# A change to a kernel

A Trainium2 kernel in raw Bass. Each change is traced through the code before it is run; then its result is given, and at the end why.

## The inputs

The reference program's inputs, by name, type and shape:

~~~text
x: float32 [16, 512, 256]
adj: float32 [512, 512]
L0_gnn_Wq: float32 [256, 256]
L0_gnn_Wk: float32 [256, 256]
L0_gnn_Wv: float32 [256, 256]
L1_gnn_weight: float32 [256, 256]
L1_gnn_bias: float32 [256]
L2_gnn_w3_w: float32 [256, 512]
L2_gnn_w3_b: float32 [256]
L2_gnn_u3_w: float32 [256, 256]
L2_gnn_u3_b: float32 [256]
L2_gnn_w4_w: float32 [256, 512]
L2_gnn_w4_b: float32 [256]
L2_gnn_w5_w: float32 [256, 512]
L2_gnn_w5_b: float32 [256]
L2_gnn_u5_w: float32 [256, 256]
L2_gnn_u5_b: float32 [256]
L3_gnn_Wq: float32 [256, 256]
L3_gnn_bq: float32 [256]
L3_gnn_Wk: float32 [256, 256]
L3_gnn_bk: float32 [256]
L3_gnn_Wv: float32 [256, 256]
L3_gnn_bv: float32 [256]
L3_gnn_Wo: float32 [256, 256]
L3_gnn_bo: float32 [256]
~~~

## The kernel

This version passes the check below. Parts that the changes do not touch are left out, as marked.

~~~python
import numpy as np
from contextlib import ExitStack
import concourse.bass as bass
from concourse import mybir
F32 = mybir.dt.float32
F32R = mybir.dt.float32r
ALU = mybir.AluOpType
ACT = mybir.ActivationFunctionType
AX = mybir.AxisListType
P = 128
LANES = 2
STEPS = 3
HEADS = 8
EPS = 1e-5
NEG = 1.0e9
def gnn_stack(nc, x, adj, wq0, wk0, wv0, w1, b1, w3, bw3, u3, bu3, w4, bw4, w5, bw5, u5, bu5,
              wq, bq, wk, bk, wv, bv, wo, bo, out):
    B, N, D = x.shape
    NT = N // P
    DT = D // P
    ITERS = B // LANES
    HD = D // HEADS
    PAIRS = HEADS // 2
    HEADJOBS = LANES * HEADS
    QT = NT * HEADJOBS
    UNIT = 2 * DT * N
    LT = (NT - 1) * HEADJOBS
    RING = 3 * NT
    assert NT * D == DT * N and HD == 32 and N == 512 and D == 256
    xv = x.rearrange("(i l) (t p) d -> l i p t d", l=LANES, p=P)
    ov = out.rearrange("(i l) (t p) d -> l i p t d", l=LANES, p=P)
    with ExitStack() as ctx:
        def sb(name, shape, dt=F32):
            return ctx.enter_context(nc.sbuf_tensor(name, shape, dt))
        def sem(name):
            return ctx.enter_context(nc.semaphore(name))
        def sems(name, n=LANES):
            return [sem(f"{name}{k}") for k in range(n)]
# ... lines 39 to 42 left out
        W = {n: sb(f"W_{n}", [P, 2, DT, D], F32R) for n in wnames}
# ... lines 44 to 60 left out
        rstd = sb("rstd", [P, LANES, NT])
        rsd = sb("rsd", [P, LANES, NT])
        ssq = sb("ssq", [P, LANES, NT])
        rnorm = sb("rnorm", [P, LANES, NT])
        nmax = sb("nmax", [P, RING])
        esum = sb("esum", [P, RING])
        rsum = sb("rsum", [P, RING])
        fa = sb("fa", [P, RING * N])
        ra = sb("ra", [P, 11 * UNIT - N], F32R)
        pt_whole = sb("pt_whole", [P, N])
        def fview(word, a, b):
            return fa[:, word:word + a * b].rearrange("p (a b) -> p a b", a=a)
        def rview(unit, a, b, units=1):
            return ra[:, unit * UNIT:(unit + units) * UNIT].rearrange("p (s a b) -> p s a b", a=a, b=b)
        def f32(v):
            return v.bitcast(F32)
        H, L = 0, 1
        XNS = [rview(0, NT, D), rview(1, NT, D)]
        HTS = [rview(2, DT, N), rview(3, DT, N)]
        AB = [rview(4, DT, N), rview(5, DT, N)]
        UB = [rview(8, DT, N), rview(9, DT, N)]
        RELH = [ra[:, (2 + l) * UNIT:(3 + l) * UNIT].rearrange("p (a b) -> p a b", a=NT) for l in range(2)]
        RELL = [ra[:, (4 + l) * UNIT:(5 + l) * UNIT].rearrange("p (a b) -> p a b", a=NT) for l in range(2)]
        STK = rview(0, 2, N, units=2)
        SRC = [rview(2, 4, N, units=2), rview(4, 4, N, units=2)]
        VP = ra[:, 6 * UNIT:8 * UNIT].rearrange("p (a e c) -> p a e c", e=2, c=P)
        X3T = rview(8, DT, N)
        PT = ra[:, 9 * UNIT:].rearrange("p (s b) -> p s b", b=N)
        REL = [fview(0, NT, N), fview(NT * N, NT, N)]
        XS = [fview(0, NT, D), fview(NT * N, NT, D)]
        hT = [fview(0, DT, N), fview(DT * N, DT, N)]
        tr, tz, thv = [fview((2 + k) * DT * N, DT, N) for k in range(3)]
        SC = fview(0, RING, N)
        XIN = [fview(2 * NT * N + l * NT * D, NT, D) for l in range(LANES)]
        assert (HEADJOBS - 2) % 3 == 2
        ps = ctx.enter_context(nc.psum_tensor("ps", [P, 8, N], F32))
        def pair(b):
            return ps[:, b:b + 2, :]
        Y = (6, 4)
        QK = ((2, 3, 4, 5), (3, 2, 3, 2))
        QK_AFTER = {1: 0, 3: 1, 5: 2, 7: 3}
        def natural(b):
            return ps[:, b:b + 2, :].rearrange("p b (t d) -> p (b t) d", d=D)
        adj_in = sem("adj_loaded"); w0_in = sem("layer_0_weights_loaded"); w2_in = sem("layer_2_weights_loaded")
        w3_in = sem("other_weights_loaded"); c_dve = sem("dve_chain")
        VIA_PSUM = ["g0", "wv0", "w4", "wd", "w5", "u3", "u5"]
        WT_BANK = [4, 5, 6, 7, 0, 1, 2]
        DIRECT = ["w1", "wk", "wv", "wo", "wq"]
        s_act = sem("setup_act"); s_dve = sem("setup_dve"); s_pe = sem("setup_pe"); s_pool = sem("setup_pool")
        NW, ND = len(VIA_PSUM), len(DIRECT)
        adjT_ps, wt_ps, flag_ps, crow_ps = 0, NT, NT + NW, NT + NW + 1
        adjT_h, wt_h, lo_sum, wd_h = 0, NT, NT + NW, NT + NW + 1
        deg, adjT_l, w2_sum, wt_l = 0, 1, 1 + NT, 1 + NT + 4
        lo_flag, flag, bv_r, biases = [wt_l + NW + k for k in range(4)]
        consts, deg_r, wq_s, wd_l, mask_r, vp_zero = 0, 5, 6, 7, 7 + ND, 8 + ND
        x_in = sems("x_loaded"); out_done = sems("out_stored")
        xT_ps = sems("xT_ps"); xT_h = sems("xT_h"); xT_l = sems("xT_l")
        xs_h = sems("x_split_h"); xs_l = sems("x_split")
        y_ps = sems("y_ps"); y_h = sems("y_h"); y_l = sems("y_l")
        s_ps = sems("gram_ps"); rel_f = sems("rel_masked"); rel_h = sems("rel_h"); rel_l = sems("rel_l")
        sq_f = sems("rel_squared"); sq_s = sems("squares_summed"); ssq_ps = sems("ssq_ps")
        ssq_c = sems("ssq_copied"); rn_r = sems("rnorm_ready")
        u_ps = sems("u_ps"); u_h = sems("u_h"); u_l = sems("u_l"); o_ps = sems("o_ps")
        ln_v = sems("ln_var"); ln_r = sems("ln_rstd")
        x1s_f = sems("x1_scaled"); x1_r = sems("x1_ready"); x1s_h = sems("x1s_h"); x1s_l = sems("x1s_l"); xb_r = sems("x1_plus_bias")
        t_ps = sems("t_ps"); t_h = sems("t_h"); t_l = sems("t_l"); o1_ps = sems("o1_ps")
        x2_r = sems("x2_ready")
        hT_ps = sems("hT_ps"); hT_h = sems("hT_h")
        h_f = sems("h_ready"); hT_l = sems("hT_l")
        xn_h = sems("hn_h"); xn_l = sems("hn_l")
        tp_ps = sems("hn_ps")
        a_ps = sem("a_ps"); a_h = sem("a_h"); a_l = sem("a_l")
        r_ps = sem("r_ps"); r_t = sem("r_tanh"); z_ps = sem("z_ps"); z_t = sem("z_tanh")
        v_ps = sem("hv_ps"); v_t = sem("hv_tanh"); rh_l = sem("rh_l")
        x3_r = sems("x3_ready"); x3_ps = sems("x3T_ps"); x3_h = sems("x3T_h"); x3_l = sems("x3T_l")
        qk_ps = sems("qk_ps"); qk_h = sems("qk_h"); qk_l = sems("qk_l")
        vv_ps = sems("v_ps"); vv_h = sems("v_h"); vv_l = sems("v_l")
        stk = sems("stacked", 4)
        sc_ps = sem("score_ps"); ttr = sem("score_masked"); ex = sem("score_exp"); nrm = sem("prob_ready")
        rs_r = sem("row_sum_inverted")
        pt_ps = sem("probT_ps"); pt_h = sem("probT_h"); pt_l = sem("probT_l"); pv = sem("pv_done")
        ot_l = sem("ot_l")
        yo_ps = sems("attn_out_ps"); yo_r = sems("attn_out_read"); xc_r = sems("x3_plus_const")
        x4_r = sems("x4_ready")
        CHAIN = 48 + 8
        W3_LOADS = 4 + 8 + 7 + 2
        gates = {"dve": sem("dve_gate"), "pool": sem("pool_gate"), "sp": sem("sp_gate")}
        def settle(eng, who):
            eng.sem_inc(gates[who], 1)
# ... lines 150 to 158 left out
        def _(sp):
            def rows(ap):
                return ap.rearrange("(t p) d -> p t d", p=P)
# ... lines 162 to 182 left out
            with sp.Fori(0, ITERS) as it:
                for n in range(HEADJOBS):
                    l, h, slot = n // HEADS, n % HEADS, n % 4
                    if h % 4 == 0:
                        sp.wait_ge(qk_l[l], it * 4 + (h // 4 * 2 + 2))
                        settle(sp, "sp")
                    if n >= 4:
# ... lines 190 to 204 left out
        def _(gp):
# ... lines 206 to 214 left out
            def load_x(l, i, k):
                settle(gp, "pool")
                gp.dma_start(XIN[l], xv[l][i]).then_inc(x_in[l], 16)
            def split_x(l, k):
                gp.wait_ge(x_in[l], 16 * k + 16)
                settle(gp, "pool")
                nc.gpsimd.tensor_scalar(XNS[l][:, H], XIN[l], 1.0, 1.0, ALU.mult, ALU.mult).then_inc(xs_h[l], 1)
                gp.wait_ge(xs_h[l], k + 1)
                nc.gpsimd.tensor_tensor(XNS[l][:, L], XIN[l], f32(XNS[l][:, H]), ALU.subtract).then_inc(xs_l[l], 1)
# ... lines 224 to 230 left out
            for k, name in enumerate(DIRECT):
                gp.wait_ge(s_act, wd_h + k + 1)
                nc.gpsimd.tensor_tensor((Wo if name == "wo" else W[name])[:, L], direct[name],
                                        f32((Wo if name == "wo" else W[name])[:, H]), ALU.subtract).then_inc(s_pool, 1)
            gp.wait_ge(s_pool, wd_l + ND)
            gp.wait_ge(s_pe, crow_ps + 1)
# ... lines 237 to 239 left out
            with gp.Fori(0, ITERS) as it:
                def rstd_of(l, k):
                    gp.wait_ge(ln_v[l], it * 4 + (k + 1))
                    nc.gpsimd.tensor_tensor(rstd[:, l, :], veps[:, l, :], mhalf[:, 0:NT],
                                            ALU.pow).then_inc(ln_r[l], 1)
                def squares(l):
                    gp.wait_ge(sq_f[l], it + 1)
                    for t in range(1, NT):
                        nc.gpsimd.tensor_tensor(REL[l][:, 0], REL[l][:, 0], REL[l][:, t],
                                                ALU.add).then_inc(sq_s[l], 1)
                        if t < NT - 1:
                            gp.wait_ge(sq_s[l], it * (NT - 1) + t)
                def rnorm_of(l):
                    gp.wait_ge(ssq_c[l], it + 1)
                    nc.gpsimd.tensor_tensor(rnorm[:, l, :], ssq[:, l, :], mhalf[:, 0:NT],
                                            ALU.pow).then_inc(rn_r[l], 1)
                def add_row(l, row, signal):
                    for t in range(NT):
                        ins = nc.gpsimd.tensor_tensor(xn[:, l, t], xn[:, l, t], row[:, :], ALU.add)
                    ins.then_inc(signal[l], 1)
# ... lines 260 to 271 left out
                rstd_of(0, 2)
                for n in range(HEADJOBS):
                    for c in range(0, NT, 2):
                        gp.wait_ge(ex, it * QT + (n * NT + c + 2))
# ... lines 276 to 287 left out
                    if 2 <= n < 2 + NT:
                        if n == 2:
                            gp.wait_ge(x3_ps[0], it + 1)
                        nc.gpsimd.tensor_tensor(xn[:, 0, n - 2], xn[:, 0, n - 2], crow[:, :],
                                                ALU.add).then_inc(xc_r[0], 1)
                    if HEADS <= n < HEADS + NT:
                        if n == HEADS:
                            gp.wait_ge(x3_ps[1], it + 1)
                        nc.gpsimd.tensor_tensor(xn[:, 1, n - HEADS], xn[:, 1, n - HEADS], crow[:, :],
                                                ALU.add).then_inc(xc_r[1], 1)
# ... lines 298 to 305 left out
        def _(act):
            def copy(dst, src):
                return nc.scalar.copy(dst, src)
            def xT_hi(l, k):
                act.wait_ge(xT_ps[l], k + 1)
                copy(HTS[l][:, H], pair(4 * l)).then_inc(xT_h[l], 1)
            def y_hi(l, k):
                act.wait_ge(y_ps[l], k + 1)
                copy(AB[l][:, H], pair(Y[l])).then_inc(y_h[l], 1)
            for t in range(NT):
                act.wait_ge(s_pe, adjT_ps + t + 1)
# ... lines 317 to 325 left out
            for name in DIRECT:
                if name == "wq":
                    act.wait_ge(s_pool, wq_s + 1)
                copy((Wo if name == "wo" else W[name])[:, H], direct[name]).then_inc(s_act, 1)
            for l in range(LANES):
                y_hi(l, 0)
# ... lines 332 to 334 left out
            with act.Fori(0, ITERS) as it:
                v = it + 1
                def hi(dst, src, ready, signal, value=None):
                    act.wait_ge(ready, v if value is None else value)
                    copy(dst, src).then_inc(signal, 1)
                def hi_tiles(dst, b, ready, signal):
                    for o in range(DT):
                        hi(dst[:, H, o], ps[:, b + o], ready, signal, it * DT + (o + 1))
                def enter(l, b):
                    hi(HTS[l][:, H], pair(b), hT_ps[l], hT_h[l])
                    act.wait_ge(hT_l[l], it * 3 + 1)
                    copy(hT[l], pair(b)).then_inc(h_f[l], 1)
                def rel_hi(l):
                    for c in range(2):
                        t = slice(2 * c, 2 * c + 2)
                        hi(RELH[l][:, t], REL[l][:, t], rel_f[l], rel_h[l], it * 2 + (c + 1))
                def x1s_hi(l):
                    for c in range(2):
                        t = slice(2 * c, 2 * c + 2)
                        hi(XNS[l][:, H, t], XS[l][:, t], x1s_f[l], x1s_h[l], it * 2 + (c + 1))
                def square(l):
                    act.wait_ge(rel_l[l], v)
                    nc.scalar.activation(REL[l][:, :, :], REL[l][:, :, :], ACT.Square).then_inc(sq_f[l], 1)
# ... lines 358 to 366 left out
                hi_tiles(AB[1], 4, t_ps[1], t_h[1])
                hi(XNS[0][:, H], xn[:, 0], x2_r[0], xn_h[0])
                enter(0, 2)
                for j in range(STEPS):
                    for l in range(LANES):
                        m = it * 6 + (j * 2 + l + 1)
                        o = 1 - l
                        hi(AB[0][:, H], pair(0), a_ps, a_h, m)
                        if j + l > 0 and not (l == 1 and j == STEPS - 1):
                            hi(HTS[o][:, H], hT[o], h_f[o], hT_h[o], it * 4 + (j + 1 + l))
                        if j + l > 0 and not (l == 1 and j == STEPS - 1):
                            hi(XNS[o][:, H], natural(6), tp_ps[o], xn_h[o], it * 3 + (j + l))
                        act.wait_ge(r_ps, m)
                        for d in range(DT):
                            ins = nc.scalar.activation(tr[:, d], ps[:, 2 + d], ACT.Tanh,
                                                       bias=cols[:, BR, d:d + 1], scale=0.5)
                        ins.then_inc(r_t, 1)
                        if l == 0 and j == 0:
                            hi(XNS[1][:, H], xn[:, 1], x2_r[1], xn_h[1])
                            enter(1, 6)
                        act.wait_ge(z_ps, m)
                        for d in range(DT):
                            ins = nc.scalar.activation(tz[:, d], ps[:, 2 + d], ACT.Tanh,
                                                       bias=cols[:, BZ, d:d + 1], scale=0.5)
                        ins.then_inc(z_t, 1)
                        if l == 1 and j == STEPS - 1:
                            hi(X3T[:, H], pair(0), x3_ps[0], x3_h[0])
                        act.wait_ge(v_ps, m)
                        for d in range(DT):
                            ins = nc.scalar.activation(thv[:, d], ps[:, 4 + d], ACT.Tanh,
                                                       bias=cols[:, BH, d:d + 1])
                        ins.then_inc(v_t, 1)
                def qk_hi(l, i):
                    d, k = i // 2, i % 2
                    act.wait_ge(qk_ps[l], it * 4 + (i + 1))
                    nc.scalar.activation(SRC[l][:, d, 2 * k], ps[:, QK[l][i]], ACT.Identity,
                                         bias=cols[:, (BQ, BK)[k], d:d + 1]).then_inc(qk_h[l], 1)
                def v_hi(l, b):
                    act.wait_ge(s_pool, vp_zero + 1)
                    act.wait_ge(vv_ps[l], v)
                    src = natural(b).rearrange("p t (j e c) -> p (t j) e c", e=2, c=HD)
                    copy(VP[:, :, 0, 0:HD], src[:, :, 0])
                    copy(VP[:, :, 1, 2 * HD:3 * HD], src[:, :, 1]).then_inc(vv_h[l], 1)
                for i in range(4):
                    qk_hi(0, i)
                for n in range(-2, HEADJOBS + 1):
                    def prob_hi(q):
                        if 0 <= n < HEADJOBS:
                            if n > 0:
                                act.wait_ge(pv, it * QT + ((n - 1) * NT + q + 1))
                            hi(PT[:, 2 * q + H] if q < NT - 1 else pt_whole[:, :], ps[:, 4 + q], pt_ps, pt_h, it * QT + (n * NT + q + 1))
                    def exponentials(q):
                        if n + 2 < HEADJOBS:
                            g = ((n + 2) * NT + q) % RING
                            act.wait_ge(ttr, it * QT + ((n + 2) * NT + q + 1 + 2))
                            nc.scalar.activation(SC[:, g], SC[:, g], ACT.Exp, bias=nmax[:, g:g + 1], scale=-1.0,
                                                 accum_out=esum[:, g:g + 1]).then_inc(ex, 1)
                    prob_hi(0)
                    prob_hi(1)
                    exponentials(0)
                    if n - 1 in QK_AFTER:
                        qk_hi(1, QK_AFTER[n - 1])
                    prob_hi(2)
                    exponentials(1)
                    if n == -2:
                        v_hi(0, 2)
                    if n == 0:
                        hi(X3T[:, H], pair(2), x3_ps[1], x3_h[1])
                    prob_hi(3)
                    exponentials(2)
                    exponentials(3)
                    if n == HEADS:
                        v_hi(1, 0)
                for l in range(LANES):
                    xT_hi(l, it + 1)
                for l in range(LANES):
                    y_hi(l, it + 1)
        @block.vector
        def _(dve):
            TT, STT, TS = nc.vector.tensor_tensor, nc.vector.scalar_tensor_tensor, nc.vector.tensor_scalar
            steps = [0]
            def prep(ins):
                steps[0] += 1
                ins.then_inc(c_dve, 1)
            def settled():
                dve.wait_ge(c_dve, steps[0])
            def xT_lo(l, k):
                dve.wait_ge(xT_h[l], k + 1)
                TT(HTS[l][:, L], pair(4 * l), f32(HTS[l][:, H]), ALU.subtract).then_inc(xT_l[l], 1)
            def y_lo(l, k):
                dve.wait_ge(y_h[l], k + 1)
                TT(AB[l][:, L], pair(Y[l]), f32(AB[l][:, H]), ALU.subtract).then_inc(y_l[l], 1)
            dve.wait_ge(adj_in, 16)
            prep(nc.vector.reduce_sum(dtmp[:, 0, :], adj_n[:, :, :], AX.X))
            settled()
            TS(dtmp[:, 1, :], dtmp[:, 0, :], 1.2e-38, None, ALU.max).then_inc(s_dve, 1)
            for t in range(NT):
                dve.wait_ge(s_act, adjT_h + t + 1)
                TT(adjT[:, L, t], ps[:, t, :], f32(adjT[:, H, t]), ALU.subtract).then_inc(s_dve, 1)
            dve.wait_ge(w2_in, 16 * 5)
            prep(TT(st4[:, :, 0:D], st4[:, :, 0:D], st4[:, :, D:2 * D], ALU.add))
            prep(TT(st3[:, :, 0:D], st3[:, :, 0:D], st3[:, :, D:2 * D], ALU.add))
            settled()
            dve.sem_inc(s_dve, 1)
            TT(st3[:, :, 0:D], st3[:, :, 0:D], st4[:, :, 0:D], ALU.subtract).then_inc(s_dve, 1)
            TT(st5[:, :, 0:D], st5[:, :, 0:D], st5[:, :, D:2 * D], ALU.add).then_inc(s_dve, 1)
            TS(stu5, stu5, 0.5, None, ALU.mult).then_inc(s_dve, 1)
# ... lines 474 to 506 left out
            with dve.Fori(0, ITERS) as it:
                v = it + 1
                done = [0]
                def link(ins):
                    done[0] += 1
                    ins.then_inc(c_dve, 1)
                    dve.wait_ge(c_dve, it * CHAIN + (steps[0] + done[0]))
                def lo(dst, src, hi, wait_sem, value, signal):
                    dve.wait_ge(wait_sem, value)
                    TT(dst, src, f32(hi), ALU.subtract).then_inc(signal, 1)
                def lo_tile(dst, b, o, ready, signal):
                    lo(dst[:, L, o], ps[:, b + o], dst[:, H, o], ready, it * DT + (o + 1), signal)
                def statistics(l):
                    for t in range(NT):
                        ins = nc.vector.bn_stats(stats[:, l, t, :], xn[:, l, t, :])
                    link(ins)
                    settle(dve, "dve")
                    for t in range(NT):
                        ins = nc.vector.bn_aggr(mv[:, l, t, :], stats[:, l, t, :])
                    link(ins)
                    TS(veps[:, l, :], mv[:, l, :, 1], EPS, None, ALU.add).then_inc(ln_v[l], 1)
                def normalize(l, k, signal):
                    dve.wait_ge(ln_r[l], it * 4 + (k + 1))
                    if k == 0:
                        link(TT(rsd[:, l, :], rstd[:, l, :], dinv[:, :], ALU.mult))
                        for t in range(NT):
                            ins = TS(XS[l][:, t], xn[:, l, t], mv[:, l, t, 0:1], rsd[:, l, t:t + 1],
                                     ALU.subtract, ALU.mult)
                            if t % 2:
                                ins.then_inc(x1s_f[l], 1)
                        for c in range(2):
                            t = slice(2 * c, 2 * c + 2)
                            lo(XNS[l][:, L, t], XS[l][:, t], XNS[l][:, H, t], x1s_h[l], it * 2 + (c + 1), x1s_l[l])
                    for t in range(NT):
                        ins = TS(xn[:, l, t], xn[:, l, t], mv[:, l, t, 0:1], rstd[:, l, t:t + 1],
                                 ALU.subtract, ALU.mult)
                    ins.then_inc(signal[l], 1)
                def residual(l, b, scale, x):
                    for t in range(NT):
                        ins = STT(xn[:, l, t], natural(b)[:, t], scale[:, t:t + 1], x[:, t],
                                  ALU.mult, ALU.add)
                    link(ins)
                def rel_of(l):
                    dve.wait_ge(s_ps[l], v)
                    for c in range(2):
                        t = slice(2 * c, 2 * c + 2)
                        TT(REL[l][:, t], pair(4 * l + 2 * c), adj_n[:, t], ALU.mult).then_inc(rel_f[l], 1)
                    for c in range(2):
                        t = slice(2 * c, 2 * c + 2)
                        dve.wait_ge(rel_h[l], it * 2 + (c + 1))
                        ins = TT(RELL[l][:, t], REL[l][:, t], f32(RELH[l][:, t]), ALU.subtract)
                    ins.then_inc(rel_l[l], 1)
                def norms(l):
                    dve.wait_ge(ssq_ps[l], v)
                    nc.vector.tensor_copy(ssq[:, l, :], ps[:, 4 * l, 0:NT]).then_inc(ssq_c[l], 1)
                def after_layer_0(l):
                    dve.wait_ge(rn_r[l], v)
                    dve.wait_ge(o_ps[l], v)
                    dve.wait_ge(out_done[l], it * 16 + 16)
                    dve.wait_ge(s_pool, wd_l + ND)
                    residual(l, 4 * l + 2, rnorm[:, l], XIN[l])
                    statistics(l)
                def after_layer_1(l):
                    dve.wait_ge(o1_ps[l], v)
                    dve.wait_ge(xb_r[l], v)
                    residual(l, 4 * l + 2, dinv, xn[:, l])
                    if l == 1:
                        enter_layer_2(0, 2)
                    statistics(l)
                def enter_layer_2(l, b):
                    dve.wait_ge(hT_h[l], it * 3 + 1)
                    TT(HTS[l][:, L], pair(b), f32(HTS[l][:, H]), ALU.subtract).then_inc(hT_l[l], 1)
                rel_of(0)
                rel_of(1)
                lo_tile(UB[0], 0, 0, u_h[0], u_l[0])
                lo_tile(UB[0], 0, 1, u_h[0], u_l[0])
                lo_tile(UB[1], 4, 0, u_h[1], u_l[1])
                norms(0)
                after_layer_0(0)
                lo_tile(UB[1], 4, 1, u_h[1], u_l[1])
                normalize(0, 0, x1_r)
                norms(1)
                after_layer_0(1)
                lo_tile(AB[0], 0, 0, t_h[0], t_l[0])
                lo_tile(AB[0], 0, 1, t_h[0], t_l[0])
                normalize(1, 0, x1_r)
                after_layer_1(0)
                lo_tile(AB[1], 4, 0, t_h[1], t_l[1])
                lo_tile(AB[1], 4, 1, t_h[1], t_l[1])
                normalize(0, 1, x2_r)
                lo(XNS[0][:, L], xn[:, 0], XNS[0][:, H], xn_h[0], it * 3 + 1, xn_l[0])
                after_layer_1(1)
                def after_layer_2(l, count):
                    dve.wait_ge(tp_ps[l], count)
                    link(TT(xn[:, l], natural(6), xn[:, l], ALU.add))
                    statistics(l)
                def qk_lo(l, i):
                    d, k = i // 2, i % 2
                    dve.wait_ge(qk_h[l], it * 4 + (i + 1))
                    STT(SRC[l][:, d, 2 * k + L], ps[:, QK[l][i]], cols[:, (BQ, BK)[k], d:d + 1],
                        f32(SRC[l][:, d, 2 * k]), ALU.add, ALU.subtract).then_inc(qk_l[l], 1)
                for j in range(STEPS):
                    for l in range(LANES):
                        m = it * 6 + (j * 2 + l + 1)
                        o = 1 - l
                        last = l == 1 and j == STEPS - 1
                        lo(AB[0][:, L], pair(0), AB[0][:, H], a_h, m, a_l)
                        if j + l == 0:
                            normalize(1, 1, x2_r)
                        if j + l > 0 and not last:
                            lo(HTS[o][:, L], hT[o], HTS[o][:, H], hT_h[o], it * 3 + (j + 1 + l), hT_l[o])
                            lo(XNS[o][:, L], natural(6), XNS[o][:, H], xn_h[o], it * 3 + (j + 1 + l), xn_l[o])
                        if last:
                            after_layer_2(0, it * 3 + 3)
                        dve.wait_ge(r_t, m)
                        if j == 0:
                            dve.wait_ge(h_f[l], it * 4 + 1)
                        link(STT(tr, tr, 1.0, hT[l], ALU.add, ALU.mult))
                        link(nc.vector.tensor_copy(AB[1][:, H], tr))
                        TT(AB[1][:, L], tr, f32(AB[1][:, H]), ALU.subtract).then_inc(rh_l, 1)
                        if l == 0 and j == 0:
                            lo(XNS[1][:, L], xn[:, 1], XNS[1][:, H], xn_h[1], it * 3 + 1, xn_l[1])
                            enter_layer_2(1, 6)
                        if last:
                            normalize(0, 2, x3_r)
                            lo(X3T[:, L], pair(0), X3T[:, H], x3_h[0], v, x3_l[0])
                        dve.wait_ge(v_t, m + 1)
                        link(TT(thv, thv, hT[l], ALU.subtract))
                        dve.wait_ge(z_t, m + 1)
                        link(STT(tz, tz, 1.0, thv, ALU.add, ALU.mult))
                        if last:
                            qk_lo(0, 0)
                            qk_lo(0, 1)
                        STT(hT[l], tz, 0.5, hT[l], ALU.mult, ALU.add).then_inc(h_f[l], 1)
                def v_lo(l, b):
                    dve.wait_ge(vv_h[l], v)
                    src = natural(b).rearrange("p t (j e c) -> p (t j) e c", e=2, c=HD)
                    TT(VP[:, :, 0, HD:2 * HD], src[:, :, 0], f32(VP[:, :, 0, 0:HD]), ALU.subtract)
                    TT(VP[:, :, 1, 3 * HD:4 * HD], src[:, :, 1], f32(VP[:, :, 1, 2 * HD:3 * HD]),
                       ALU.subtract).then_inc(vv_l[l], 1)
                def after_layer_3(l):
                    dve.wait_ge(yo_ps[l], v)
                    dve.wait_ge(xc_r[l], it * NT + NT)
                    TT(xn[:, l], natural(2), xn[:, l], ALU.add).then_inc(yo_r[l], 1)
                qk_lo(0, 2)
                qk_lo(0, 3)
                dve.wait_ge(s_pool, mask_r + 1)
                for n in range(-2, HEADJOBS + 1):
                    def masked(q):
                        if n + 2 < HEADJOBS:
                            g = ((n + 2) * NT + q) % RING
                            dve.wait_ge(sc_ps, it * QT + ((n + 2) * NT + q + 1))
                            if n >= 1 and q == 0:
                                dve.wait_ge(pt_ps, it * QT + n * NT)
                            settle(dve, "dve")
                            nc.vector.tensor_tensor_reduce(
                                out=SC[:, g], in0=ps[:, ((n + 2) * NT + q) % 2], in1=mask[:, q], scale=-1.0,
                                scalar=3.0e38, op0=ALU.add, op1=ALU.min, accum_out=nmax[:, g:g + 1]
                            ).then_inc(ttr, 1)
                    def prob_lo(q):
                        if 0 <= n < HEADJOBS:
                            lo(PT[:, 2 * q + L], ps[:, 4 + q], PT[:, 2 * q + H], pt_h, it * QT + (n * NT + q + 1), pt_l)
                    masked(0)
                    masked(1)
                    if n == -1:
                        v_lo(0, 2)
                        normalize(1, 2, x3_r)
                    if n == 0:
                        lo(X3T[:, L], pair(2), X3T[:, H], x3_h[1], v, x3_l[1])
                    prob_lo(0)
                    if n - 1 in QK_AFTER:
                        qk_lo(1, QK_AFTER[n - 1])
                    masked(2)
                    prob_lo(1)
                    masked(3)
                    prob_lo(2)
                    if n == -2:
                        after_layer_2(1, it * 3 + 3)
                    if n >= 2 and n % 2 == 0:
                        pr = n // 2 - 1
                        tile, k = (pr % PAIRS) // 2, 2 * (pr % 2)
                        dst, src = SRC[pr // PAIRS], ps[:, 2 + pr % 2]
                        dve.wait_ge(pv, it * QT + n * NT)
                        link(nc.vector.tensor_copy(dst[:, tile, k + H], src))
                        TT(dst[:, tile, k + L], src, f32(dst[:, tile, k + H]), ALU.subtract).then_inc(ot_l, 1)
                    if n == HEADS:
                        v_lo(1, 0)
                        after_layer_3(0)
                        dve.wait_ge(yo_r[0], v)
                        statistics(0)
                    if n == HEADS + 1:
                        normalize(0, 3, x4_r)
                for l in range(LANES):
                    xT_lo(l, it + 1)
                after_layer_3(1)
                dve.wait_ge(yo_r[1], v)
                statistics(1)
                y_lo(0, it + 1)
                normalize(1, 3, x4_r)
                y_lo(1, it + 1)
                assert done[0] == CHAIN, done
        @block.tensor
        def _(pe):
            mm = nc.tensor.matmul
            def mm3(dst, w_h, w_l, m_h, m_l, first, last):
                mm(dst, w_h, m_h, start=first, stop=False)
                mm(dst, w_l, m_h, start=False, stop=False)
                return mm(dst, w_h, m_l, start=False, stop=last)
            def through(b, w, src, first=True, last=True, again=False, lo_ready=None):
                for o in range(DT):
                    c = slice(o * P, (o + 1) * P)
                    for d in range(DT):
                        mm(ps[:, b + o, :], w[:, H, d, c], src[:, H, d], start=first and d == 0, stop=False,
                           skip_group_check=again)
                        mm(ps[:, b + o, :], w[:, L, d, c], src[:, H, d], start=False, stop=False,
# ... lines 722 to 724 left out
                for o in range(DT):
                    for d in range(DT):
                        ins = mm(ps[:, b + o, :], w[:, H, d, o * P:(o + 1) * P], src[:, L, d], start=False,
                                 stop=last and d == DT - 1, skip_group_check=again)
                return ins
            def gather(b, xs, mh, ml, o):
                c = slice(o * P, (o + 1) * P)
                for t in range(NT):
                    ins = mm3(ps[:, b + o, :], xs[:, H, t, c], xs[:, L, t, c], mh[:, t], ml[:, t],
                              t == 0, t == NT - 1)
                return ins
# ... lines 736 to 755 left out
                def hi_part(t):
                    for d in range(DT):
                        c = slice(t * P, (t + 1) * P)
                        mm(dst[:, t], src[:, H, d, c], w[:, H, d], start=d == 0, stop=False)
                        mm(dst[:, t], src[:, H, d, c], w[:, L, d], start=False, stop=False)
                def lo_part(t):
                    for d in range(DT):
                        ins = mm(dst[:, t], src[:, L, d, t * P:(t + 1) * P], w[:, H, d], start=False,
                                 stop=d == DT - 1)
                    return ins
# ... lines 766 to 775 left out
            def transpose_nodes(b, src):
                for d in range(DT):
                    for t in range(NT):
                        ins = nc.tensor.transpose(ps[:, b + d, t * P:(t + 1) * P], src[:, t, d * P:(d + 1) * P],
                                                  ident[:, :])
                return ins
            def transpose_features(b, src):
                dst = natural(b)
                for t in range(NT):
                    for d in range(DT):
                        ins = nc.tensor.transpose(dst[:, t, d * P:(d + 1) * P], src[:, d, t * P:(t + 1) * P],
                                                  ident[:, :])
                return ins
# ... lines 789 to 811 left out
            def x_transposed(l, k):
                pe.wait_ge(x_in[l], 16 * k + 16)
                transpose_nodes(4 * l, XIN[l]).then_inc(xT_ps[l], 1)
            def y_of(l, k):
                pe.wait_ge(xT_l[l], k + 1)
                through(Y[l], W["g0"], HTS[l]).then_inc(y_ps[l], 1)
# ... lines 818 to 831 left out
            with pe.Fori(0, ITERS) as it:
                v = it + 1
                def gram(l):
                    pe.wait_ge(y_l[l], v)
                    for t in range(NT):
                        c = slice(t * P, (t + 1) * P)
                        for d in range(DT):
                            ins = mm3(ps[:, 4 * l + t, :], HTS[l][:, H, d, c], HTS[l][:, L, d, c],
                                      AB[l][:, H, d], AB[l][:, L, d], d == 0, d == DT - 1)
                    ins.then_inc(s_ps[l], 1)
                def u_of(l, o):
                    if o == 0:
                        pe.wait_ge(rel_l[l], v)
                        pe.wait_ge(xs_l[l], v)
                    gather(4 * l, XNS[l], RELH[l], RELL[l], o).then_inc(u_ps[l], 1)
                def out_0(l):
                    pe.wait_ge(u_l[l], it * DT + DT)
                    pe.wait_ge(sq_s[l], it * (NT - 1) + (NT - 1))
                    for t in range(NT):
                        ins = mm(ps[:, 4 * l, t:t + 1], REL[l][:, 0, t * P:(t + 1) * P], ones1[:, :],
                                 start=True, stop=True)
                    ins.then_inc(ssq_ps[l], 1)
                    to_natural(4 * l + 2, UB[l], W["wv0"]).then_inc(o_ps[l], 1)
                def t_of(l):
                    pe.wait_ge(x1s_h[l], it * 2 + 2)
                    gather_adj(4 * l, XNS[l], (x1s_l[l], it * 2 + 2), t_ps[l])
                def out_1(l):
                    pe.wait_ge(s_pool, wd_l + ND)
                    pe.wait_ge(t_h[l], it * DT + DT)
                    to_natural(4 * l + 2, AB[l], W["w1"], (t_l[l], it * DT + DT)).then_inc(o1_ps[l], 1)
                def h_transposed(l, b):
                    pe.wait_ge(x2_r[l], v)
                    transpose_nodes(b, xn[:, l]).then_inc(hT_ps[l], 1)
# ... lines 865 to 876 left out
                h_transposed(0, 2)
                def x3_transposed(l, b):
                    pe.wait_ge(x3_r[l], v)
                    transpose_nodes(b, xn[:, l]).then_inc(x3_ps[l], 1)
                for j in range(STEPS):
                    for l in range(LANES):
# ... lines 883 to 897 left out
                        through(2, W["w4"], AB[0], first=False, lo_ready=(a_l, m)).then_inc(r_ps, 1)
                        pe.wait_ge(v_t, m)
                        through(4, W["w5"], AB[0], last=False)
                        if l == 0 and j == 0:
                            h_transposed(1, 6)
                        pe.wait_ge(r_t, m)
                        through(2, W["wd"], AB[0], first=False, again=True).then_inc(z_ps, 1)
                        if l == 1 and j == STEPS - 1:
                            x3_transposed(0, 0)
                        pe.wait_ge(rh_l, m)
                        through(4, W["u5"], AB[1], first=False).then_inc(v_ps, 1)
                def qk_of(l, i):
                    w = W[("wq", "wk")[i % 2]]
                    c = slice(i // 2 * P, (i // 2 + 1) * P)
                    dst = ps[:, QK[l][i], :]
                    for d in range(DT):
                        mm(dst, w[:, H, d, c], X3T[:, H, d], start=d == 0, stop=False)
                        mm(dst, w[:, L, d, c], X3T[:, H, d], start=False, stop=False)
                    pe.wait_ge(x3_l[l], v)
                    for d in range(DT):
                        ins = mm(dst, w[:, H, d, c], X3T[:, L, d], start=False, stop=d == DT - 1)
                    ins.then_inc(qk_ps[l], 1)
                pe.wait_ge(x3_h[0], v)
                pe.wait_ge(z_t, it * 6 + 7)
                qk_of(0, 0)
                qk_of(0, 1)
                pe.wait_ge(v_t, it * 6 + 7)
                qk_of(0, 2)
                qk_of(0, 3)
                pe.wait_ge(qk_l[0], it * 4 + 2)
                to_natural(2, X3T, W["wv"]).then_inc(vv_ps[0], 1)
                pe.wait_ge(h_f[1], it * 4 + 4)
                transpose_features(6, hT[1]).then_inc(tp_ps[1], 1)
                for n in range(-2, HEADJOBS + 1):
                    if 0 <= n < HEADJOBS:
                        pe.wait_ge(nrm, it * QT + (n + 1) * NT)
                    s = n - 1
                    pr = s // 2
                    if n >= 1:
                        if n == 1:
                            pe.wait_ge(x3_l[1], v)
                        if s in (2, 4, 6):
                            pe.wait_ge(qk_l[1], it * 4 + s // 2)
                        if s % 2 == 0 and pr % PAIRS >= 2:
                            pe.wait_ge(ot_l, it * (HEADJOBS // 2) + (pr - 1))
                        if s == HEADS:
                            pe.wait_ge(yo_r[0], v)
                            pe.wait_ge(vv_l[1], v)
                    if n == HEADS + 1:
                        pe.wait_ge(vv_l[1], v)
                    for k in range(NT):
                        if n >= 1 and k < NT - 1:
                            pe.wait_ge(pt_l, it * LT + (s * (NT - 1) + k + 1))
                        elif n >= 1:
                            pe.wait_ge(pt_h, it * QT + (s + 1) * NT)
                        if n == 0 and k == 0:
                            pe.wait_ge(qk_l[0], it * 4 + 4)
                        if n == 0 and k == 2:
                            pe.wait_ge(ln_v[1], it * 4 + 3)
                        if 0 <= n < HEADJOBS:
                            for q in range(NT):
                                ins = nc.tensor.transpose(ps[:, 4 + k, q * P:(q + 1) * P],
                                                          SC[:, (n * NT + q) % RING, k * P:(k + 1) * P],
                                                          ident[:, :])
                            ins.then_inc(pt_ps, 1)
                        if n >= 1:
                            w = VP[:, k * PAIRS + pr % PAIRS, s % 2, :]
                            dst = ps[:, 2 + pr % 2, :]
                            if k < NT - 1:
                                mm(dst, w, PT[:, 2 * k + H], start=s % 2 == 0 and k == 0, stop=False)
                                mm(dst, w, PT[:, 2 * k + L], start=False, stop=False).then_inc(pv, 1)
                            else:
                                mm(dst, f32(w), pt_whole[:, :], start=False, stop=s % 2 == 1).then_inc(pv, 1)
                        if n == 0 and k == 2:
                            pe.wait_ge(vv_l[0], v)
                            x3_transposed(1, 2)
                        if n + 2 < HEADJOBS:
                            g = (n + 2) * NT + k
                            if k == 0:
                                slot = (n + 2) % 4
                                pe.wait_ge(stk[slot], it * (64 * HEADJOBS // 4) + 64 * ((n + 2) // 4 + 1))
                            pe.wait_ge(ttr, it * QT + (g + 1))
                            mm(ps[:, g % 2, :], STK[:, slot, 0, k * P:(k + 1) * P], STK[:, slot, 1, :],
                               start=True, stop=True).then_inc(sc_ps, 1)
                    if n in QK_AFTER:
                        i = QK_AFTER[n]
                        if i > 0:
                            pe.wait_ge(ot_l, it * (HEADJOBS // 2) + i)
                        qk_of(1, i)
                    if n == HEADS:
                        pe.wait_ge(ttr, it * QT + ((n + 3) * NT + 2))
                        to_natural(0, X3T, W["wv"]).then_inc(vv_ps[1], 1)
                    if n == HEADJOBS:
                        pe.wait_ge(ttr, it * QT + (QT + 2))
                        for l in range(LANES):
                            x_transposed(l, it + 1)
                    if n == HEADS or n == HEADJOBS:
                        l = n // HEADS - 1
                        pe.wait_ge(ot_l, it * (HEADJOBS // 2) + n // 2)
                        if l == 0:
                            pe.wait_ge(qk_l[1], it * 4 + 4)
                        dst = natural(2)
                        for t in range(NT):
                            c = slice(t * P, (t + 1) * P)
                            for pr in range(PAIRS):
                                k = 2 * (pr % 2)
                                ins = mm3(dst[:, t], SRC[l][:, pr // 2, k + H, c], SRC[l][:, pr // 2, k + L, c],
                                          Wo[:, H, pr], Wo[:, L, pr], pr == 0, pr == PAIRS - 1)
                        ins.then_inc(yo_ps[l], 1)
                for l in range(LANES):
                    y_of(l, it + 1)
_INS = ["x", "adj", "L0_gnn_Wq", "L0_gnn_Wk", "L0_gnn_Wv", "L1_gnn_weight", "L1_gnn_bias",
        "L2_gnn_w3_w", "L2_gnn_w3_b", "L2_gnn_u3_w", "L2_gnn_u3_b", "L2_gnn_w4_w", "L2_gnn_w4_b",
        "L2_gnn_w5_w", "L2_gnn_w5_b", "L2_gnn_u5_w", "L2_gnn_u5_b",
        "L3_gnn_Wq", "L3_gnn_bq", "L3_gnn_Wk", "L3_gnn_bk", "L3_gnn_Wv", "L3_gnn_bv", "L3_gnn_Wo", "L3_gnn_bo"]
def kernel(**inputs):
    import concourse.bacc as bacc
    from concourse.bass_utils import run_bass_kernel_spmd
    nc = bacc.Bacc("TRN2", target_bir_lowering=False, num_devices=1)
    arrays, args = {}, []
    for name in _INS:
        a = np.ascontiguousarray(inputs[name])
        arrays[f"in_{name}"] = a
        args.append(nc.dram_tensor(f"in_{name}", a.shape, mybir.dt.from_np(a.dtype), kind="ExternalInput").ap())
    shape = tuple(inputs["x"].shape)
    args.append(nc.dram_tensor("out_0", shape, F32, kind="ExternalOutput").ap())
    gnn_stack(nc, *args)
# ... lines 1025 to 1027 left out
~~~

## The check

Each version is built for the chip and then run in the instruction-level simulator with its race detector on. The run must end, and the outputs must be finite and agree with the reference within bounds. A version can fail by a data race, a semaphore race, a deadlock, NaN or inf, wrong values, a read of memory that it has not written, or a refusal by the build. The simulator fills memory that was never written with NaN and refuses most reads of bytes that still belong to an earlier tile.

## Change 1, to the kernel above

~~~diff
--- before.py
+++ after.py
@@ -97,8 +97,8 @@
         def pair(b):
             return ps[:, b:b + 2, :]
         Y = (6, 4)
-        QK = ((2, 3, 4, 5), (3, 2, 3, 2))
-        QK_AFTER = {1: 0, 3: 1, 5: 2, 7: 3}
+        QK = ((2, 3, 4, 5), (3, 3, 2, 3))
+        QK_AFTER = {0: 0, 1: 1, 3: 2, 5: 3}
         def natural(b):
             return ps[:, b:b + 2, :].rearrange("p b (t d) -> p (b t) d", d=D)
         adj_in = sem("adj_loaded"); w0_in = sem("layer_0_weights_loaded"); w2_in = sem("layer_2_weights_loaded")
@@ -424,14 +424,14 @@
                     prob_hi(0)
                     prob_hi(1)
                     exponentials(0)
+                    if n == 0:
+                        hi(X3T[:, H], pair(6), x3_ps[1], x3_h[1])
                     if n - 1 in QK_AFTER:
                         qk_hi(1, QK_AFTER[n - 1])
                     prob_hi(2)
                     exponentials(1)
                     if n == -2:
                         v_hi(0, 2)
-                    if n == 0:
-                        hi(X3T[:, H], pair(2), x3_ps[1], x3_h[1])
                     prob_hi(3)
                     exponentials(2)
                     exponentials(3)
@@ -570,8 +570,6 @@
                     dve.wait_ge(o1_ps[l], v)
                     dve.wait_ge(xb_r[l], v)
                     residual(l, 4 * l + 2, dinv, xn[:, l])
-                    if l == 1:
-                        enter_layer_2(0, 2)
                     statistics(l)
                 def enter_layer_2(l, b):
                     dve.wait_ge(hT_h[l], it * 3 + 1)
@@ -595,6 +593,7 @@
                 lo_tile(AB[1], 4, 1, t_h[1], t_l[1])
                 normalize(0, 1, x2_r)
                 lo(XNS[0][:, L], xn[:, 0], XNS[0][:, H], xn_h[0], it * 3 + 1, xn_l[0])
+                enter_layer_2(0, 2)
                 after_layer_1(1)
                 def after_layer_2(l, count):
                     dve.wait_ge(tp_ps[l], count)
@@ -672,7 +671,7 @@
                         v_lo(0, 2)
                         normalize(1, 2, x3_r)
                     if n == 0:
-                        lo(X3T[:, L], pair(2), X3T[:, H], x3_h[1], v, x3_l[1])
+                        lo(X3T[:, L], pair(6), X3T[:, H], x3_h[1], v, x3_l[1])
                     prob_lo(0)
                     if n - 1 in QK_AFTER:
                         qk_lo(1, QK_AFTER[n - 1])
@@ -934,10 +933,8 @@
                     s = n - 1
                     pr = s // 2
                     if n >= 1:
-                        if n == 1:
-                            pe.wait_ge(x3_l[1], v)
                         if s in (2, 4, 6):
-                            pe.wait_ge(qk_l[1], it * 4 + s // 2)
+                            pe.wait_ge(qk_l[1], it * 4 + (s // 2 + 1))
                         if s % 2 == 0 and pr % PAIRS >= 2:
                             pe.wait_ge(ot_l, it * (HEADJOBS // 2) + (pr - 1))
                         if s == HEADS:
@@ -953,7 +950,8 @@
                         if n == 0 and k == 0:
                             pe.wait_ge(qk_l[0], it * 4 + 4)
                         if n == 0 and k == 2:
-                            pe.wait_ge(ln_v[1], it * 4 + 3)
+                            x3_transposed(1, 6)
+                            pe.wait_ge(x3_l[1], v)
                         if 0 <= n < HEADJOBS:
                             for q in range(NT):
                                 ins = nc.tensor.transpose(ps[:, 4 + k, q * P:(q + 1) * P],
@@ -968,9 +966,6 @@
                                 mm(dst, w, PT[:, 2 * k + L], start=False, stop=False).then_inc(pv, 1)
                             else:
                                 mm(dst, f32(w), pt_whole[:, :], start=False, stop=s % 2 == 1).then_inc(pv, 1)
-                        if n == 0 and k == 2:
-                            pe.wait_ge(vv_l[0], v)
-                            x3_transposed(1, 2)
                         if n + 2 < HEADJOBS:
                             g = (n + 2) * NT + k
                             if k == 0:
@@ -981,8 +976,12 @@
                                start=True, stop=True).then_inc(sc_ps, 1)
                     if n in QK_AFTER:
                         i = QK_AFTER[n]
-                        if i > 0:
-                            pe.wait_ge(ot_l, it * (HEADJOBS // 2) + i)
+                        if i == 0:
+                            pe.wait_ge(vv_l[0], v)
+                        elif i == 1:
+                            pe.wait_ge(qk_l[1], it * 4 + 1)
+                        else:
+                            pe.wait_ge(ot_l, it * (HEADJOBS // 2) + (i - 1))
                         qk_of(1, i)
                     if n == HEADS:
                         pe.wait_ge(ttr, it * QT + ((n + 3) * NT + 2))
~~~

### Trace

1. The diff, hunk by hunk.
 - `QK[1]` becomes `(3, 3, 2, 3)` and `QK_AFTER` becomes `{0: 0, 1: 1, 3: 2, 5: 3}`. This alters banks 2 and 3 and lane 1's q/k schedule on PE, ACT and DVE.
 - ACT: the X3T hi copy for lane 1 reads `pair(6)` and moves to after `exponentials(0)` at n=0.
 - DVE: `enter_layer_2(0, 2)` moves from inside `after_layer_1(1)` to before it (banks 2, 3, HTS[0], hT_h[0], hT_l[0]).
 - DVE: the X3T lo subtraction reads `pair(6)`.
 - PE: the x3_l[1] wait at n=1 goes, and the qk_l[1] threshold becomes s//2+1.
 - PE: at n=0, k=2, the ln_v[1] wait is replaced by `x3_transposed(1, 6)` plus a wait on x3_l[1]. The old transpose to bank 2 and its vv_l[0] wait go.
 - PE: the guards before `qk_of(1, i)` become vv_l[0] for i=0, qk_l[1]≥1 for i=1, and ot_l≥i-1 otherwise.

2. Are banks 6 and 7 free when `x3_transposed(1, 6)` writes them? Their last writer is `transpose_features(6, hT[1])` (tp_ps[1]). The printed reader of that third result is DVE's `after_layer_2(1, it * 3 + 3)` at n=-2. ACT's `natural(6)` copies are skipped for the last step. The transpose waits `x3_r[1]`, which DVE signals in `normalize(1, 2, x3_r)` at n=-1, after the `link` that waits for that read to complete. The banks are free. The dropped ln_v[1] wait is implied too, since x3_r follows ln_v through Pool's ln_r.

3. Are they free again for the probability transposes? Bank 6 (k=2) and bank 7 (k=3) are written only after `pe.wait_ge(x3_l[1], v)`. DVE's x3_l follows its read of `pair(6)`, and that read waits x3_h, which follows ACT's read. The two readers are thus also ordered against each other, so no ACT/DVE collision arises.

4. Can that wait in mid-trip deadlock? At n=0 PE first issues k=0 and k=1: pt_ps reaches 1 and 2, and scores g=8 and g=9 are issued, needing ttr≥9 and ≥10 (masked indices 6 and 7, DVE trip -1, with the constant offset of 2 that ACT's `+ 2` also shows).
 ACT at n=0 needs pt_ps 1 and 2, then ttr 11 for `exponentials(0)`, which is masked index 8, from score 8. It then reaches the X3T copy.
 DVE does `masked(0)` and `masked(1)` (sc_ps 9 and 10), then waits x3_h. Nothing in this chain needs k=2's pt_ps. Had the ACT copy stayed after `prob_hi(2)`, it would have needed pt_ps 3, which PE issues only after x3_l; the moved line avoids that cycle.

5. Does x3_r[1] itself need PE beyond this point? It is produced on DVE at n=-1. Its ln_r comes from a Pool call in left-out lines. DVE n=0 comes after that normalize in program order in both versions, and PE has not changed before k=2 of n=0. The printed lines give no new dependency.

6. Can ACT overwrite X3T while lane 0's V product still reads it? The old vv_l[0] wait before the transpose is gone. X3T's earlier readers on PE are `qk_of(0, ...)` and `to_natural(2, X3T, W["wv"])`, all matmuls issued before the transposes whose last instruction raises x3_ps[1]. The Trainium skill's TensorE page says matmuls start and complete in program order, and its transpose is a matmul with a mode bit. ACT also passed `vv_ps[0]` in `v_hi(0, 2)` at n=-2. DVE's half follows x3_h. The overwrite is ordered.

7. Is lane 0's V in banks 2 and 3 read before it is overwritten? ACT reads it at n=-2 and DVE at n=-1, ending in vv_l[0]. The next writers are `qk_of(1, 0)` into bank 3 after n=0, behind `pe.wait_ge(vv_l[0], v)`, and the PV product into bank 2 at n=1, later on PE. The same wait covers VP's first read by PV at n=1. It precedes every consumer.

8. Banks of PV against q/k. PV uses bank 2 at n=1,2 (pr 0), bank 3 at n=3,4 (pr 1), bank 2 at n=5,6, bank 3 at n=7,8.
 - i=0: bank 3 after n=0; x3_l[1] was already met in k=2.
 - i=1: bank 3 after n=1, behind qk_l[1]≥1, so i=0 has been read by ACT and DVE.
 - n=3, s=2: PV starts bank 3 behind qk_l[1]≥2, so i=1 is read.
 - i=2: bank 2 after n=3, behind ot_l≥1, which DVE raises at n=2 after pv≥8, so pr 0 is evacuated.
 - n=5, s=4: qk_l[1]≥3 and ot_l≥1, so bank 2 is free.
 - i=3: bank 3 after n=5, behind ot_l≥2 (DVE n=4, pv≥16).
 - n=7, s=6: qk_l[1]≥4 and ot_l≥2.
 Each open PV group (bank 2 after n=1, 3 after n=3, 2 after n=5) lies in the other bank from the q/k group, so no start flag clears its bits.

9. Can the i=1 wait hang? At n=1 PE finishes its k loop with ttr≥16 for g=15, masked index 13, which is DVE's `masked(1)` at n=1. DVE then does `prob_lo(0)` (pt_h 5, from ACT after pt_ps 5 and pv 1) and `qk_lo(1, 0)`. ACT's `qk_hi(1, 0)` at n=1 follows `exponentials(0)`, which needs ttr 15, from DVE's `masked(0)`. Its qk_ps was issued after n=0. PE's wait is met. At n=2, both engines process i=1 after `masked(0)` and `masked(1)`, before PE's n=3 needs qk_l≥2; `masked(0)` wants pt_ps≥8, from PE n=1. Trips 4 and 6 follow the same pattern.

10. SRC[1] occupies units 4 and 5, shared with AB, and is now written one or two trips earlier. AB's last PE readers are the `through` products before v_ps, all ahead of qk_ps[1] on PE; DVE's AB reads precede a_l and rh_l, which PE consumed. SP's visible qk_l[1] waits (≥2, ≥4) still name the same increments. At n=8 the V product into banks 0 and 1 and the attention output into bank 2 keep their waits.

11. `enter_layer_2(0, 2)` before `after_layer_1(1)`: does hT_h[0] depend on anything DVE does later? ACT's order is `hi_tiles(AB[1])`, `hi(XNS[0])`, `enter(0, 2)`. These need t_ps[1], x2_r[0] and hT_ps[0]. DVE has already issued AB[1]'s lo tiles and x2_r[0]. PE's `h_transposed(0, 2)` waits x2_r[0]; the lines just before it are left out, but what moved behind the wait is only `residual(1, ...)`, whose signal is c_dve, used in the printed code by DVE alone. Banks 2 and 3 were read by `residual(0)` before x2_r[0]. HTS[0]'s old readers on PE precede hT_ps. `link` calls are unchanged in number, so CHAIN holds, and statistics(1) still follows residual's linked wait.

12. Operand legality: the pairs at bank 6 have the shape of those at bank 2, the transposes are fp32, and ACT and DVE may read PSUM. Each DVE subtraction takes one PSUM input.

13. Weighing: no fault was met. The riskiest new access is the transpose into banks 6 and 7 in the middle of the probability transposes, closed by `pe.wait_ge(x3_l[1], v)` and the earlier ACT copy. The next is bank 3 used twice running, closed by qk_l[1]≥1 and then ≥2. The residual risk lies in left-out Pool and PE lines. The forecast is a pass.

Verdict before the run: it passes the check (chance of passing: 90 in 100).

### Result

The version passed the check.

## Why change 1 passed

A near version deadlocked:

~~~text
DeadlockException: Deadlock detected!
simulate(): machine quiescent with 17 timeline(s) still parked — deadlock:
  Core 0: PE waits for DVE, DVE waits for ACT, ACT waits for PE.
  The program has branches, so an instruction said to be still to come may never run.
  Core 0: PE is stuck at I-3724 (Matmult, kernel.py:957): x3T_l1 (Sem210) is 0 and must be >= 1. DVE I-1998 (TensorTensor, kernel.py:516) would add 1, but DVE is stuck at it.
  Core 0: DVE is stuck at I-1998 (TensorTensor, kernel.py:516): x3T_h1 (Sem208) is 
~~~

From that version to this one:

~~~diff
--- before.py
+++ after.py
@@ -425,4 +425,6 @@
                     prob_hi(1)
                     exponentials(0)
+                    if n == 0:
+                        hi(X3T[:, H], pair(6), x3_ps[1], x3_h[1])
                     if n - 1 in QK_AFTER:
                         qk_hi(1, QK_AFTER[n - 1])
@@ -431,6 +433,4 @@
                     if n == -2:
                         v_hi(0, 2)
-                    if n == 0:
-                        hi(X3T[:, H], pair(6), x3_ps[1], x3_h[1])
                     prob_hi(3)
                     exponentials(2)
~~~

The fragile place is ACT's lane 1 X3T copy at n=0. On PE, `x3_transposed(1, 6)` and `pe.wait_ge(x3_l[1], v)` now stand before the k=2 probability transposes, so only pt_ps 1 and 2 have been issued when PE waits. DVE raises x3_l[1] after x3_h[1], and ACT raises x3_h[1] by `hi(X3T[:, H], pair(6), x3_ps[1], x3_h[1])`. In this version that copy precedes `prob_hi(2)`, which in the first iteration needs pt_ps 3. Before it, ACT needs only pt_ps 1 and 2 and ttr 11 (two counts plus nine masked tiles, through index 8). None of these needs k=2.

In the near version the copy came after `prob_hi(2)` and `exponentials(1)`. Its message shows PE at x3T_l1 = 0, DVE stuck on x3T_h1, and ACT waiting for PE. The text is cut before naming ACT's instruction; the wait in `prob_hi(2)` is likely, since the moved copy is the only difference. The rule, from the code and the message, is that each engine runs its stream in order, so a wait must not precede work that its signaller needs first.

The same PE wait keeps banks 6 and 7 until ACT and DVE have read them. A simulator pass does not settle behaviour on a chip; not run there.

The trace in hindsight. The forecast was right. Step 4 decided it, and it also predicted the near version's cycle: the copy after `prob_hi(2)` would need pt_ps 3, issued only after x3_l.
One step is false in a detail. Step 10 says "the attention output into bank 2"; `dst = natural(2)` with four tiles of 256 fills banks 2 and 3. The conclusion stands, because qk_l[1] ≥ 4 and ot_l ≥ 4 precede that write at n=8.
Step 9 is also loose in a detail: at n=2 only DVE reaches i=1 after both `masked(0)` and `masked(1)`; ACT's `qk_hi(1, 1)` follows `exponentials(0)`, which waits for `masked(0)` alone. The conclusion stands.
Step 5 rested on Pool lines left out and step 11 on PE lines left out before `h_transposed(0, 2)`. The pass settles that neither produced a deadlock in the simulated run.

To carry over. When a PE wait is moved ahead of part of a tile loop, check that each engine in the chain behind that wait reaches its signalling line without first needing the tiles PE has not yet issued.
